# A change to a kernel

A Trainium2 kernel in raw Bass. Each change is traced through the code before it is run; then its result is given, and at the end why.

## The inputs

From the reference program:

~~~python
kernel_name = 'mk_flamingo_gated_d1_seqx_r4_8d9d30'
~~~

The reference program's inputs, by name, type and shape:

~~~text
x: float32 [2, 1024, 256]
ctx_1024: float32 [2, 77, 256]
mask_BxS_ff1: float32 [2, 1024]
mask_BxS2_ik0: int32 [2, 77]
g_xattn: float32 [1]
g_ffn: float32 [1]
L0_xattn_Ws: float32 [256, 256]
L0_xattn_W: float32 [256, 256]
L0_xattn_w: float32 [256, 1]
L0_xattn_b: float32 [1, 256]
L0_xattn_Wcw: float32 [1, 256]
L0_xattn_bcw: float32 [1]
L0_xattn_Wcb: float32 [1, 256]
L0_xattn_bcb: float32 [1]
L0_ffn_router_w: float32 [8, 256]
L0_ffn_w1: float32 [8, 1024, 256]
L0_ffn_w2: float32 [8, 256, 1024]
~~~

## The kernel

This version passes the check below. Parts that the changes do not touch are left out, as marked.

~~~python
from contextlib import ExitStack
import concourse.bass as bass
from concourse import mybir
ALU = mybir.AluOpType
ACT = mybir.ActivationFunctionType
AX = mybir.AxisListType
F32 = mybir.dt.float32
I32 = mybir.dt.int32
U32 = mybir.dt.uint32
P = 128
B, S, D, T = 2, 1024, 256, 77
E, H = 8, 1024
DC, HC = D // P, H // P
NTOK = B * S
QT = 512
NQ, TPQ = NTOK // QT, QT // P
CG = 4
RS = -(-T // CG)
TP = RS * CG
NBLK = RS * DC
HB = 4
# ... lines 22 to 24 left out
TABLES = (5, 6, 8)
BASE = (0, 5, 11, 19)
SURE = 19
def worst_case():
    lost = {0}
    for n, q, base in zip(TABLES, (1, 2, 3), BASE):
        after = set()
# ... lines 32 to 41 left out
    return SURE + max((2 * NTOK - P * SURE + w + E * (P - 1)) // P for w in lost)
NT = worst_case()
NT_LAST = NT - SURE
TABLES = TABLES + (NT_LAST,)
CAP = NTOK + P
PADROW = E * CAP
NROWS = PADROW + P
# ... lines 49 to 56 stand in the diff
    def __call__(self, ins, first=None):
        self.n += 1
# ... lines 59 to 65 stand in the diff
    with ExitStack() as ctx:
        def sb(name, shape, dt=F32):
            return ctx.enter_context(nc.sbuf_tensor(name, shape, dt))
        def sem(name):
            return ctx.enter_context(nc.semaphore(name))
        w1_st = sb("w1_st", [P, 2, DC, H])
        w2_sb = sb("w2_sb", [P, E, HC, D])
        featT = sb("featT", [P, DC, NQ, QT])
        hbuf = sb("hbuf", [P, HB, CG, QT])
        x_res = sb("x_res", [P, TPQ, D])
        text = sb("text", [P, DC * (D + B * TP)])
        rows = sb("rows", [P, TPQ, ROW])
        W_sb = sb("W_sb", [P, DC, D])
        sc = sb("sc", [P, TPQ, TP])
        tmp = sb("tmp", [P, 2, TPQ, TP])
        rhoT = tmp[:].rearrange("p a t c -> p (a t c)")[:, 0:QT]
        ident = sb("ident", [P, P])
        before = sb("before", [P, P])
        ones = sb("ones", [P, P])
        wpad = sb("wpad", [P, DC, 64])
        txtb = sb("txtb", [P, DC, B, TP])
        cwb = sb("cwb", [P, B, 2, TP])
        mneg = sb("mneg", [P, B, TP])
        cols = sb("cols", [P, 4, DC])
# ... lines 90 to 94 left out
        mv = sb("mv", [P, NTOK // P, 2])
        var = sb("var", [P, TPQ])
        rstd = sb("rstd", [P, NTOK // P])
# ... lines 98 to 128 left out
        full_i = sb("full_i", [P, E], I32)
# ... lines 130 to 144 left out
        tab_e = sb("tab_e", [P, NT], I32)
        tab_r = sb("tab_r", [P, NT], I32)
        tab_o = sb("tab_o", [P, NT, E])
        pad_r = sb("pad_r", [P, E], I32)
        pad = sb("pad", [P, ROW])
# ... lines 150 to 159 stand in the diff
        ctx_sb = text[:, DC * D:DC * (D + B * TP)].rearrange("p (c t) -> p c t", c=DC)
        wrep = x_res[:].rearrange("p t d -> p (t d)")[:, 0:2 * DC * P].rearrange("p (k c m) -> p k c m", k=2, c=DC)
        mask_i = sc[:, 0:B, :].bitcast(I32)
        xn = rows[:, :, 0:D]
        scratch = nc.dram_tensor("row_scratch", [NROWS, ROW], F32, kind="Internal").ap()
        def bank(name, n=1):
            return ctx.enter_context(nc.psum_tensor(name, [P, n * 512], F32))
        rho = [bank("rho0"), bank("rho1")]
        misc = [bank("misc0"), bank("misc1")]
        h_ps = bank("h_ps", 2)
        lg_bank = bank("lg_bank")
        y_bank = bank("y_bank")
# ... lines 172 to 177 stand in the diff
        fill_in = sem("fill_in")
        pads_in = sem("pads_in")
        pool_const = sem("pool_const")
# ... lines 181 to 183 left out
        setup_sb = sem("setup_sb")
# ... lines 185 to 191 left out
        xn_ok = sem("xn_ok")
        xnT_ps_ok = sem("xnT_ps_ok")
        xnT_sb_ok = sem("xnT_sb_ok")
        feat_ps_ok = sem("feat_ps_ok")
        feat_sb_ok = sem("feat_sb_ok")
        sum_ok = sem("sum_ok")
# ... lines 198 to 207 left out
        x1_out = sem("x1_out")
# ... lines 209 to 219 left out
        xs_in = [sem("xs_in" + str(n)) for n in range(4)]
        w1_in = [sem("w1_in0"), sem("w1_in1")]
        xsT_ok = sem("xsT_ok")
        h_ps_ok = sem("h_ps_ok")
        hg_ok = sem("hg_ok")
        meta_ok = sem("meta_ok")
        y_ps_ok = sem("y_ps_ok")
        y_ok = sem("y_ok")
        added = sem("added")
        N_CONST = 4
        POOL_CONSTS = 11
        DVE_CONSTS = 5
        x_rows = x.rearrange("b s d -> (b s) d").rearrange("(t p) d -> p t d", p=P)
        out_rows = out.rearrange("(t p) d -> p t d", p=P)
        PE_P = {13 * k + d: (k + 1, s) for k in range(NQ - 1)
                for d, s in ((1, "turn"), (4, "project0"), (6, "project1"), (7, "route"))}
        PE_P[0] = (0, "route")
        DVE_P = {13 * k + d: (k + 1, s) for k in range(NQ - 1)
                 for d, s in ((0, "stats"), (3, "norm"), (6, "turned"), (9, "projected0"), (11, "projected1"))}
        DVE_P[38] = (NQ - 1, "routed")
        PE_S = {4: "count"}
        ACT_S = [{}, {(1, 2): "exp", (3, 0): "tanh", (5, 2): "exp_router"},
                 {(2, 1): "exp", (4, 0): "tanh", (6, 1): "exp_router"},
# ... lines 243 to 254 stand in the diff
        for name, places in (("up0", UP), ("up1", tuple(u + 2 for u in UP)), ("down0", DOWN), ("down1", tuple(d + 2 for d in DOWN))):
            for i, g in enumerate(places):
                if g < LAST:
                    PE_TILE.setdefault(g, []).append((name, i))
        ACT_TILE = {g: i for i, g in enumerate(GELU) if g < LAST}
        DVE_TILE = {}
        for name, places in (("x", XOUT), ("y", YOUT)):
# ... lines 262 to 280 stand in the diff
            sp.dma_start(W_sb[:], W.rearrange("(c p) e -> p c e", p=P)).then_inc(W_in, 16)
            sp.dma_start(mask_i[:, :, 0:T], mask.partition_broadcast(P)).then_inc(consts_in, 16)
# ... lines 283 to 289 stand in the diff
            sp.wait_ge(pool_const, POOL_CONSTS)
            sp.dma_start(scratch[PADROW:NROWS, :], pad[:]).then_inc(fill_in, 16)
            def res_load(q):
                if q == 0:
                    sp.wait_ge(setup_ps, 4)
                else:
                    sp.wait_ge(x1_out, 16 * q)
                    sp.wait_ge(x2_ok, q)
                sp.dma_start(x_res[:], x_rows[:, TPQ * q:TPQ * (q + 1), :]).then_inc(xres_in, 16)
            def x1_store(q):
                sp.wait_ge(x1_ok, q + 1)
                sp.dma_start(out_rows[:, TPQ * q:TPQ * (q + 1), :], x_res[:]).then_inc(x1_out, 16)
            def pads(nth):
                sp.wait_ge(padrow_ok, nth + 1)
# ... lines 304 to 326 stand in the diff
                for i in tiles:
                    xs_load(i, i % 4)
            def weights_of(*tiles):
# ... lines 330 to 393 stand in the diff
            g.memset(negh[:], -0.5).then_inc(pool_const, 1)
            g.memset(ident[:], 0.0).then_inc(pool_const, 1)
            g.memset(ones[:], 1.0).then_inc(pool_const, 1)
            pool.wait_ge(pool_const, 3)
            g.affine_select(out=ident[:], in_=ident[:], compare_op=ALU.not_equal, fill=1.0, base=0,
                            pattern=[[-1, P]], channel_multiplier=1).then_inc(pool_const, 1)
            g.affine_select(out=before[:], in_=ones[:], compare_op=ALU.is_gt, fill=0.0, base=0,
                            pattern=[[1, P]], channel_multiplier=-1).then_inc(pool_const, 1)
            g.iota(tokid[:], pattern=[[P, NTOK // P]], base=0, channel_multiplier=1).then_inc(pool_const, 1)
            g.iota(iota8[:], pattern=[[1, E]], base=0, channel_multiplier=0,
                   allow_small_or_imprecise_dtypes=True).then_inc(pool_const, 1)
            g.iota(iotan[:], pattern=[[1, NT_LAST]], base=0, channel_multiplier=0,
                   allow_small_or_imprecise_dtypes=True).then_inc(pool_const, 1)
            g.memset(pad[:], 0.0).then_inc(pool_const, 1)
            g.iota(iota16[:], pattern=[[0, 2], [1, E]], base=0, channel_multiplier=0,
                   allow_small_or_imprecise_dtypes=True).then_inc(pool_const, 1)
            pool.wait_ge(pool_const, 9)
            g.iota(pad[:, D:D + 1].bitcast(I32), pattern=[[0, 1]], base=NTOK,
                   channel_multiplier=1).then_inc(pool_const, 1)
            pool.wait_ge(pool_const, POOL_CONSTS)
            pool.dma_start(out[NTOK:NTOK + P, :], pad[:, 0:D]).then_inc(added, 16)
            for q in range(NQ):
                pool.wait_ge(var1_ok, q + 1)
                g.tensor_tensor(rstd[:, TPQ * q:TPQ * (q + 1)], var[:], negh[:], ALU.pow).then_inc(rstd1_ok, 1)
# ... lines 418 to 420 left out
            def scatter(q):
                pool.wait_ge(pool_const, POOL_CONSTS)
                if q:
                    for i in range(BASE[q] - 4, BASE[q]):
                        pool.wait_ge(xs_in[i % 4], 80 * (i // 4 + 1))
                pool.wait_ge(rows_ok, q + 1)
                for t in range(TPQ):
                    for k in range(2):
# ... lines 429 to 474 stand in the diff
                if m:
                    h = hbuf[:, k % HB, 0:m, :]
                    ins = s.activation(h, h, ACT.Tanh)
                    if m == n:
                        ins.then_inc(h_ok, 1)
                    if (k, at) in ACT_S[q]:
                        settle(ACT_S[q][k, at], q - 1)
                for j in range(m, n):
                    ins = s.activation(hbuf[:, k % HB, j, :], featT[:, c, q, :],
                                       ACT.Tanh, bias=txtb[:, c, bb, CG * r + j:CG * r + j + 1])
                    at += 1
                    if j == n - 1:
                        ins.then_inc(h_ok, 1)
                    if (k, at) in ACT_S[q]:
                        settle(ACT_S[q][k, at], q - 1)
            def settle(step, q):
                if step == "exp":
                    act.wait_ge(shifted_ok, q + 1)
                    s.activation(sc[:], sc[:], ACT.Exp).then_inc(exp_ok, 1)
                elif step == "tanh":
                    act.wait_ge(ws_ok, q + 1)
                    s.activation(wt[:], ws[:], ACT.Tanh).then_inc(wt_ok, 1)
                elif step == "exp_router":
                    act.wait_ge(pick_ok, q + 1)
# ... lines 499 to 505 stand in the diff
                for k in range(NBLK):
                    tanh_block(q, k, q // 2)
                    if NBLK * q + k in ACT_TILE:
                        i = ACT_TILE[NBLK * q + k]
                        gelu(i, i % 2)
            gelu(13, 1)
            settle("exp", NQ - 1)
# ... lines 513 to 551 stand in the diff
                    e = int(step[-1])
                    pe.wait_ge(xnT_sb_ok, DC * (q + 1))
                    for c in range(DC):
                        ins = t.matmul(misc[e][:], W_sb[:, c, e * P:(e + 1) * P], xnT[:, c, :],
                                       start=(c == 0), stop=(c == DC - 1))
                    ins.then_inc(feat_ps_ok, 1)
            def route(q):
                pe.wait_ge(xnT_sb_ok, DC * (q + 1))
                for n in range(TPQ):
                    at = (TPQ * q + n) * E
                    for c in range(DC):
                        ins = t.matmul(lg_bank[:, at:at + E], xnT[:, c, n * P:(n + 1) * P], rT[:, c, :],
                                       start=(c == 0), stop=(c == DC - 1))
                ins.then_inc(route_ps_ok, 1)
            def rho_block(q, k):
                r, c = k // DC, k % DC
                pe.wait_ge(h_ok, NBLK * q + k + 1)
                n = CG if r < RS - 1 else T - CG * (RS - 1)
                for j in range(n):
                    last = r == RS - 1 or (r == RS - 2 and j >= T - CG * (RS - 1))
                    ins = t.matmul(rho[q % 2][32 * j:32 * j + 32, :], wpad[:, c, 31 - r:63 - r], hbuf[:, k % HB, j, :],
                                   start=(k == 0), stop=(last and c == DC - 1), skip_group_check=True)
                ins.then_inc(h_used, 1)
            def settle(step, q):
                if step == "turn_scores":
                    pe.wait_ge(rhoT_ok, q + 1)
                    for n in range(TPQ):
                        ins = t.transpose(misc[0][:, n * P:(n + 1) * P], rhoT[:, n * P:(n + 1) * P], ident[:])
                    ins.then_inc(rho_ps_ok, 1)
                elif step == "count":
                    pe.wait_ge(pick_ok, q + 1)
                    m = pick[:, 2].rearrange("p t e -> p (t e)")
                    t.matmul(misc[1][:, 0:TPQ * E], before[:], m, start=True, stop=True)
                    t.matmul(misc[1][:, TPQ * E:2 * TPQ * E], ones[:], m, start=True,
                             stop=True).then_inc(count_ps_ok, 1)
            def up(i, par, count, half):
# ... lines 588 to 594 stand in the diff
                        ins = t.matmul(h_ps[:, k * P:(k + 1) * P],
                                       w1_st[:, par, c, k * P:(k + 1) * P], xsT[:, par, :, c, :],
                                       start=(c == 0), stop=(c == DC - 1))
                if half == 1:
                    ins.then_inc(h_ps_ok, 1)
# ... lines 600 to 606 stand in the diff
                                   start=(c == 0), stop=(c == HC - 1))
# ... lines 608 to 614 stand in the diff
                    settle("turn_scores", q - 1)
                for k in range(NBLK):
                    todo = PE_TILE.get(NBLK * q + k, ())
# ... lines 618 to 623 left out
                    if q == 0 and k in PE_P:
                        if k == 0:
                            pe.wait_ge(consts_in, 16 * N_CONST)
                        if PE_P[k][1] == "route":
                            route(PE_P[k][0])
                        else:
                            prepare(PE_P[k][1], PE_P[k][0])
                    if q and k in PE_S:
                        settle(PE_S[k], q - 1)
                    for name, i in todo:
                        if name in ("up0", "up1"):
# ... lines 635 to 649 stand in the diff
            gate_projections()
            quarter(0)
            pe.wait_ge(feat_sb_ok, DC * NQ)
            pe.wait_ge(w_in, 16 * E)
            for q in range(1, NQ):
                quarter(q)
            e = expert(12)
# ... lines 657 to 671 stand in the diff
        @block.vector
        def _(dve):
            v = nc.vector
            loaded = (consts_in, 16 * N_CONST)
            v.memset(wpad[:], 0.0).then_inc(dve_const, 1)
            ctx4 = ctx_sb.rearrange("p c (b t) -> p (c b) t", b=B)
            v.memset(ctx4[:, :, T:TP], 0.0).then_inc(dve_const, 1)
            v.memset(mneg[:, :, T:TP], FILL).then_inc(dve_const, 1)
            def constants():
                dve.wait_ge(consts_in, 16 * N_CONST)
                dve.wait_ge(dve_const, 1)
                for c in range(DC):
                    v.tensor_copy(wpad[:, c, 31:32], cols[:, 0, c:c + 1])
                v.tensor_scalar(mneg[:, :, 0:T], mask_i[:, :, 0:T], 1.0, NEG, ALU.subtract,
                                ALU.mult).then_inc(dve_const, 1)
                dve.wait_ge(pool_const, POOL_CONSTS)
                for k in range(2):
                    for c in range(DC):
                        ins = v.tensor_scalar(wrep[:, k, c, :], ones[:], cols[:, 2 + k, c:c + 1], None, ALU.mult)
                ins.then_inc(dve_const, 1)
                v.tensor_scalar(region[:], iota8[:], float(CAP), None, ALU.mult)
# ... lines 693 to 713 stand in the diff
                        ins = v.bn_aggr(mv[:, TPQ * q + n, :], stats[:, n, :])
                    ins.then_inc(mv_ok, 1)
                    dve.wait_ge(mv_ok, q + 1)
                    v.tensor_scalar(var[:], mv[:, TPQ * q:TPQ * (q + 1), 1], EPS, None, ALU.add).then_inc(var1_ok, 1)
                elif step == "norm":
# ... lines 719 to 727 stand in the diff
                    v.tensor_copy(lg_n[:].rearrange("p t e -> p (t e)"), lg_bank[:, 0:NTOK // P * E]).then_inc(route_ok, 1)
                    dve.wait_ge(route_ok, 1)
# ... lines 730 to 742 stand in the diff
                    ins = v.tensor_scalar(hbuf[:, k % HB, j:j + 1, :], featT[:, c, q:q + 1, :],
                                          txtb[:, c, bb, CG * r + j:CG * r + j + 1], None, ALU.add)
                ins.then_inc(sum_ok, 1)
            link = Link(dve, s_link, 0)
            tlink = Link(dve, r_link, 0)
            def settle(step, q, bb):
                def wide(a, n, axis=2):
                    shape = list(a.shape)
                    shape.insert(axis, n)
                    return a.unsqueeze(axis).to_broadcast(shape)
                if step == "scores_out":
                    dve.wait_ge(h_used, NBLK * (q + 1))
                    v.tensor_copy(rhoT, rho[q % 2][:]).then_inc(rhoT_ok, 1)
                elif step == "mask":
                    dve.wait_ge(rho_ps_ok, q + 1)
                    scores = misc[0][:].rearrange("p (n j r) -> p n r j", n=TPQ, j=CG)[:, :, 0:RS, :]
                    m = wide(mneg[:, bb if isinstance(bb, int) else bass.ds(bb, 1), :].rearrange(
                        "p (r j) -> p r j" if isinstance(bb, int) else "p o (r j) -> p (o r) j", j=CG), TPQ, 1)
                    link(v.tensor_tensor(sc[:].rearrange("p n (r j) -> p n r j", j=CG), scores, m, ALU.add))
                    link(v.tensor_reduce(mx[:], sc[:], AX.X, ALU.max))
                    v.tensor_tensor(sc[:], sc[:], wide(mx[:], TP), ALU.subtract).then_inc(shifted_ok, 1)
# ... lines 764 to 775 left out
                elif step == "affine":
                    at = slice(TPQ * q, TPQ * (q + 1))
# ... lines 778 to 849 left out
            def ranks(q):
# ... lines 851 to 865 left out
                tlink(v.scalar_tensor_tensor(place_at[:, E:2 * E], shift[:], float(P), start[:], ALU.mult, ALU.add))
            def table(q):
                n, at = TABLES[q], BASE[q]
# ... lines 869 to 872 left out
                v.scalar_tensor_tensor(what[:, 0, 0:n, :], tile_no, float(P),
                                       place_at[:].unsqueeze(1).to_broadcast(whole), ALU.mult, ALU.add)
                tlink(v.tensor_tensor(owns[:, 0, 0:n, :], owns[:, 0, 0:n, :], owns[:, 1, 0:n, :], ALU.subtract))
                v.tensor_tensor(what[:, 0, 0:n, :], what[:, 0, 0:n, :], owns[:, 0, 0:n, :], ALU.mult)
                v.tensor_tensor(tab_o[:, at:at + n, :], owns[:, 0, 0:n, 0:E], owns[:, 0, 0:n, E:2 * E], ALU.add)
                tlink(v.tensor_tensor(what[:, 1, 0:n, :], owns[:, 0, 0:n, :],
                                      iota16[:].unsqueeze(1).to_broadcast(whole), ALU.mult))
                tlink(v.tensor_reduce(tabf[:, :, 0:n], what[:, :, 0:n, :], AX.X, ALU.add))
                v.tensor_scalar(tab_r[:, at:at + n], tabf[:, 0, 0:n], float(PADROW), None, ALU.add)
                v.tensor_copy(tab_e[:, at:at + n], tabf[:, 1, 0:n]).then_inc(table_ok, 1)
                if q < NQ - 1:
                    v.tensor_tensor(length[:], end[:], first[:], ALU.subtract)
                    tlink(v.tensor_scalar(taken[:], first[:], -1.0, float(n), ALU.mult, ALU.add))
                    tlink(v.scalar_tensor_tensor(taken[:], taken[:], 0.0, length[:], ALU.max, ALU.min))
# ... lines 887 to 911 stand in the diff
                        for step in DVE_S[k]:
# ... lines 913 to 976 stand in the diff
    from concourse.bass_utils import run_bass_kernel_spmd
    a = {k: np.ascontiguousarray(v) for k, v in inputs.items()}
    def column(v):
        return v.reshape(DC, P).T
    laid = {
        "x": a["x"],
        "ctxT": a["ctx_1024"].transpose(2, 0, 1).reshape(DC, P, B, T).transpose(1, 0, 2, 3).reshape(P, DC * B, T),
        "mask": a["mask_BxS2_ik0"],
        "columns": np.stack([column(a["L0_xattn_" + n]) for n in ("w", "b", "Wcw", "Wcb")], axis=1),
# ... lines 986 to 989 left out
        "w2": a["L0_ffn_w2"].transpose(2, 0, 1).reshape(HC, P, E, D).transpose(1, 2, 0, 3),
# ... lines 991 to 1001 left out
~~~

## The check

Each version is built for the chip and then run in the instruction-level simulator with its race detector on. The run must end, and the outputs must be finite and agree with the reference within bounds. A version can fail by a data race, a semaphore race, a deadlock, NaN or inf, wrong values, a read of memory that it has not written, or a refusal by the build. The simulator fills memory that was never written with NaN and refuses most reads of bytes that still belong to an earlier tile.

## Change 1, to the kernel above

~~~diff
--- before.py
+++ after.py
@@ -49,8 +49,6 @@
 META = 1 + E
 ROW = D + META
 P_LINKS = 1
-def in_register(eng, value):
-    return value if isinstance(value, int) else eng.to_reg(value)
 class Link:
     def __init__(self, eng, sem, base):
         self.eng, self.sem, self.base, self.n = eng, sem, base, 0
@@ -59,7 +57,6 @@
         ins.then_inc(self.sem, 1)
         value = self.base + self.n
         if first:
-            value = in_register(self.eng, value)
             self.eng.wait_ge(*first)
         self.eng.wait_ge(self.sem, value)
 def flamingo_moe(nc, x, ctxT, mask, columns, scalars, Ws, W, router, w1, w2, out):
@@ -150,10 +147,10 @@
         xs = sb("xs", [P, 4, 4, 2 * 32])
         xmeta = sb("xmeta", [P, 4, META])
         xsT = sb("xsT", [P, 2, 4, DC, 32])
-        meta = sb("meta", [P, 4, 2])
+        meta = sb("meta", [P, 8, 2])
         gates = sb("gates", [P, 2, E])
         hgT = sb("hgT", [P, 2, HC, P])
-        y_sb = sb("y_sb", [P, 2, D])
+        y_sb = sb("y_sb", [P, 4, D])
         xp = hgT[:, 1].rearrange("p c d -> p (c d)").rearrange("p (t d) -> p t d", t=TPQ)
         xnT = hgT[:, 0].rearrange("p c d -> p (c d)").rearrange("p (c k) -> p c k", c=DC)
         Ws_sb = text[:, 0:DC * D].rearrange("p (c d) -> p c d", c=DC)
@@ -172,6 +169,7 @@
         y_ps = y_bank[:, 0:D]
         consts_in = sem("consts_in")
         x_in = sem("x_in")
+        x0_in = [sem("x0_in0"), sem("x0_in1")]
         text_in = sem("text_in")
         W_in = sem("W_in")
         w_in = sem("w_in")
@@ -243,12 +241,11 @@
                  {(2, 1): "exp", (4, 0): "tanh", (6, 1): "exp_router"}]
         DVE_S = {3: ("scores_out",), 4: ("mask",), 5: ("gates",), 6: ("affine",), 7: ("scale", "top2", "x2"),
                  8: ("place",), 10: ("x1",), 12: ("ranks",), 14: ("table",)}
-        UP = (57, 65, 73, 81, 89, 101, 108, 115, 122, 129, 136, 143, 150, 157)
+        UP = (53, 60, 67, 74, 82, 100, 107, 114, 121, 128, 135, 142, 149, 156)
         EARLY = len(UP)
-        TURN = (54,) + tuple(u + 3 for u in UP[:4]) + (98,) + tuple(u + 3 for u in UP[5:])
-        DOWN = tuple(u + 4 for u in UP[1:5]) + (97,) + tuple(u + 4 for u in UP[6:] + (157,))
-        GELU = tuple(u + 6 - (u == 115) for u in UP)
-        XOUT = tuple(t + 4 for t in TURN)
+        DOWN = tuple(u + 4 for u in UP[1:5]) + (90,) + tuple(u + 4 for u in UP[6:])
+        GELU = tuple(u + 6 for u in UP)
+        XOUT = tuple(u + (2 if i in BASE else 0) for i, u in enumerate(UP)) + (157,)
         YOUT = tuple(d + 7 for d in DOWN)
         LAST = NQ * NBLK
         PE_TILE = {}
@@ -262,19 +259,17 @@
             for i, g in enumerate(places):
                 if g < LAST:
                     DVE_TILE.setdefault(g, []).append((name, i))
-        assert [sum(g < LAST for g in at) for at in (UP, DOWN, GELU, XOUT, YOUT)] == [14, 12, 13, 14, 11]
-        DIRECT0 = range(0, NBLK, 3)
+        assert [sum(g < LAST for g in at) for at in (UP, DOWN, GELU, XOUT, YOUT)] == [14, 12, 13, 15, 11]
+        DIRECT0 = range(2, NBLK, 6)
         def summed(q, k):
             n = CG if k // DC < RS - 1 else T - CG * (RS - 1)
             if q == 0:
-                return n, n - (1 if n == CG and k in DIRECT0 else 0)
+                return n, 0 if k < DC else n - (1 if n == CG and k in DIRECT0 else 0)
             return n, n - (3 if k < 6 else 1 if k < 14 else 0)
-        QUADS = (NT - 1 - (SURE + 1)) // 4
-        LOOP_END = SURE + 1 + 4 * QUADS
         block = ctx.enter_context(nc.Block())
         @block.sync
         def _(sp):
-            sp.dma_start(xp, x_rows[:, 0:TPQ, :]).then_inc(x_in, 16)
+            sp.dma_start(xp[:, 0:2], x_rows[:, 0:2, :]).then_inc(x0_in[0], 16)
             sp.dma_start(Ws_sb, Ws.rearrange("(c p) e -> p c e", p=P)).then_inc(text_in, 16)
             sp.dma_start(ctx_sb.rearrange("p c (b t) -> p (c b) t", b=B)[:, :, 0:T], ctxT).then_inc(text_in, 16)
             sp.dma_start(cols[:], columns).then_inc(consts_in, 16)
@@ -283,7 +278,7 @@
             sp.dma_start(gs[:], scalars.partition_broadcast(P)).then_inc(consts_in, 16)
             sp.dma_start(rT[:], router).then_inc(consts_in, 16)
             for q in range(1, NQ):
-                sp.wait_ge(xn_ok, q)
+                sp.wait_ge(xn_ok, TPQ * q)
                 sp.dma_start(xp, x_rows[:, TPQ * q:TPQ * (q + 1), :]).then_inc(x_in, 16)
             for e in range(E):
                 sp.dma_start(w2_sb[:, e], w2[:, e]).then_inc(w_in, 16)
@@ -304,23 +299,23 @@
                 for e in range(E):
                     r = sp.value_load(pad_r[0:1, e:e + 1], min_val=0, max_val=NROWS - P)
                     sp.dma_start(scratch[bass.ds(r, P), :], pad[:]).then_inc(pads_in, 16)
-            def settled(q):
+            def tabled(q):
                 sp.wait_ge(table_ok, q + 1)
+            def there(q):
                 sp.wait_ge(pads_in, 16 * E * (q + 1))
                 sp.wait_ge(scattered, 16 * 2 * TPQ * (q + 1))
-                sp.wait_ge(x1_out, 16 * (q + 1))
             def xs_load(i, slot4):
-                if not (isinstance(i, int) and i < 4):
-                    sp.wait_ge(meta_ok, 2 * i - 6)
-                r = sp.value_load(tab_r[0:1, bass.ds(i, 1)], min_val=0, max_val=NROWS - P)
+                if i >= 4:
+                    sp.wait_ge(meta_ok, 2 * (i - 4) + 2)
+                r = sp.value_load(tab_r[0:1, i:i + 1], min_val=0, max_val=NROWS - P)
                 src = scratch[bass.ds(r, P), 0:D].rearrange("(a j) (b k) -> b j a k", j=32, b=4)
                 for b in range(4):
                     sp.dma_start(xs[32 * b:32 * b + 32, slot4],
                                  src[b]).then_inc(xs_in[slot4], 16)
                 sp.dma_start(xmeta[:, slot4, :], scratch[bass.ds(r, P), D:ROW]).then_inc(xs_in[slot4], 16)
             def w1_load(i, par):
-                e = sp.value_load(tab_e[0:1, bass.ds(i, 1)], min_val=0, max_val=E - 1)
-                if not (isinstance(i, int) and i < 2):
+                e = sp.value_load(tab_e[0:1, i:i + 1], min_val=0, max_val=E - 1)
+                if i >= 2:
                     sp.wait_ge(hg_ok, i - 1)
                 sp.dma_start(w1_st[:, par], w1[:, bass.ds(e, 1)].rearrange("p o c m -> p (o c) m")).then_inc(w1_in[par], 16)
             def rows_of(*tiles):
@@ -330,64 +325,56 @@
                 for i in tiles:
                     w1_load(i, i % 2)
             res_load(0)
+            pads(0)
             x1_store(0)
+            tabled(0)
+            weights_of(0, 1)
+            sp.wait_ge(fill_in, 16)
+            there(0)
+            rows_of(0, 1, 2, 3)
             res_load(1)
-            pads(0)
-            sp.wait_ge(fill_in, 16)
-            settled(0)
-            rows_of(0)
-            weights_of(0)
-            rows_of(1)
-            weights_of(1)
-            rows_of(2, 3)
             weights_of(2)
             rows_of(4)
             weights_of(3, 4)
+            pads(1)
             x1_store(1)
+            tabled(1)
+            weights_of(5, 6)
+            there(1)
+            rows_of(5, 6, 7)
             res_load(2)
-            pads(1)
-            settled(1)
-            rows_of(5)
-            weights_of(5)
-            rows_of(6)
-            weights_of(6)
-            rows_of(7, 8)
+            rows_of(8)
             weights_of(7)
             rows_of(9)
             weights_of(8)
             rows_of(10)
             weights_of(9, 10)
+            pads(2)
             x1_store(2)
+            tabled(2)
+            weights_of(11)
+            there(2)
+            rows_of(11, 12, 13, 14)
+            weights_of(12)
             res_load(3)
-            pads(2)
-            settled(2)
-            rows_of(11)
-            weights_of(11)
-            rows_of(12)
-            weights_of(12)
-            rows_of(13)
+            rows_of(15)
             weights_of(13)
-            rows_of(14, 15)
+            rows_of(16)
             weights_of(14)
-            rows_of(16, 17)
-            weights_of(15)
-            rows_of(18)
-            weights_of(16, 17)
+            rows_of(17, 18)
+            weights_of(15, 16, 17)
             pads(3)
             weights_of(18)
             x1_store(3)
-            settled(3)
-            rows_of(SURE)
-            rows_of(SURE + 1)
-            weights_of(SURE)
-            with sp.Fori(0, QUADS) as n:
-                for u in range(1, 5):
-                    xs_load(SURE + 1 + u + 4 * n, (SURE + 1 + u) % 4)
-                    w1_load(SURE + u + 4 * n, (SURE + u) % 2)
-            for i in range(LOOP_END, NT):
-                if i < NT - 1:
-                    rows_of(i + 1)
+            tabled(3)
+            weights_of(19)
+            there(3)
+            rows_of(19, 20, 21)
+            for i in range(20, NT):
                 weights_of(i)
+                if i + 2 < NT:
+                    rows_of(i + 2)
+            sp.wait_ge(x1_out, 16 * NQ)
         @block.gpsimd
         def _(pool):
             g = nc.gpsimd
@@ -429,46 +416,49 @@
                         g.indirect_dma_start(
                             out=scratch, out_offset=bass.IndirectOffsetOnAxis(ap=slot[:, k, t:t + 1], axis=0),
                             in_=rows[:, t, :], in_offset=None).then_inc(scattered, 16)
-            def add(i, slot4):
-                y_count, add_count = in_register(pool, i + 1), in_register(pool, 16 * (i + 1))
-                pool.wait_ge(pool_const, POOL_CONSTS)
-                pool.wait_ge(y_ok, y_count)
-                pool.wait_ge(added, add_count)
+            def add(i):
+                if i in BASE:
+                    pool.wait_ge(x1_out, 16 * (BASE.index(i) + 1))
+                pool.wait_ge(y_ok, i + 1)
+                pool.wait_ge(added, 16 * (i + 1))
                 g.indirect_dma_start(
-                    out=out, out_offset=bass.IndirectOffsetOnAxis(ap=meta[:, slot4, 0:1].bitcast(I32), axis=0),
-                    in_=y_sb[:, slot4 % 2, :], in_offset=None, compute_op=ALU.add).then_inc(added, 16)
+                    out=out, out_offset=bass.IndirectOffsetOnAxis(ap=meta[:, i % 8, 0:1].bitcast(I32), axis=0),
+                    in_=y_sb[:, i % 4, :], in_offset=None, compute_op=ALU.add).then_inc(added, 16)
             root(0)
             scatter(0)
-            add(0, 0)
-            add(1, 1)
+            add(0)
+            add(1)
+            add(2)
             root(1)
             scatter(1)
-            for i in range(2, 6):
-                add(i, i % 4)
+            add(3)
+            add(4)
+            add(5)
+            add(6)
             root(2)
-            add(6, 2)
             scatter(2)
-            for i in range(7, 12):
-                add(i, i % 4)
+            for i in range(7, 13):
+                add(i)
             root(3)
-            add(12, 0)
-            add(13, 1)
+            add(13)
             scatter(3)
-            for i in range(14, SURE + 1):
-                add(i, i % 4)
-            with pool.Fori(0, QUADS) as n:
-                for u in range(1, 5):
-                    add(SURE + u + 4 * n, (SURE + u) % 4)
-            for i in range(LOOP_END, NT):
-                add(i, i % 4)
+            for i in range(14, NT):
+                add(i)
             pool.wait_ge(added, 16 * (NT + 1))
         @block.scalar
         def _(act):
             s = nc.scalar
+            act.dma_start(xp[:, 2:4], x_rows[:, 2:4, :]).then_inc(x0_in[1], 16)
             act.wait_ge(consts_in, 16 * N_CONST)
             s.activation(tg[:], gs[:, 0:2], ACT.Tanh).then_inc(gate_t, 1)
+            act.wait_ge(xnT_ps_ok, DC)
+            s.activation(xnT[:, 1, :], misc[1][:], ACT.Copy).then_inc(xnT_sb_ok, 1)
+            act.wait_ge(setup_sb, DC)
             def tanh_block(q, k, bb):
-                act.wait_ge(sum_ok, NBLK * q + k + 1)
+                if q == 0 and k < DC:
+                    act.wait_ge(feat_sb_ok, k + 1)
+                else:
+                    act.wait_ge(sum_ok, NBLK * q + k + 1 - DC)
                 n, m = summed(q, k)
                 r, c = k // DC, k % DC
                 at = 0
@@ -499,7 +489,7 @@
                     s.activation(dl[:], dl[:], ACT.Exp).then_inc(rexp_ok, 1)
             def gelu(i, par):
                 act.wait_ge(h_ps_ok, i + 1)
-                if not (isinstance(i, int) and i < 2):
+                if i >= 2:
                     act.wait_ge(y_ps_ok, i - 1)
                 s.activation(hgT[:, par].rearrange("p c k -> p (c k)"), h_ps[:], ACT.Gelu).then_inc(hg_ok, 1)
             for q in range(NQ):
@@ -513,39 +503,38 @@
             settle("tanh", NQ - 1)
             gelu(14, 0)
             settle("exp_router", NQ - 1)
-            for i in range(15, SURE + 1):
-                gelu(i, i % 2)
-            with act.Fori(0, QUADS) as n:
-                for u in range(1, 5):
-                    gelu(SURE + u + 4 * n, (SURE + u) % 2)
-            for i in range(LOOP_END, NT):
+            for i in range(15, NT):
                 gelu(i, i % 2)
         @block.tensor
         def _(pe):
             t = nc.tensor
+            pe.wait_ge(pool_const, 4)
+            for n in range(10):
+                t.matmul(rho[1][:, 0:P], ident[:], ident[:], start=True, stop=True)
             pe.wait_ge(text_in, 16 * 2)
             pe.wait_ge(dve_const, 2)
             for e in range(DC):
                 for c in range(DC):
-                    ins = t.matmul(misc[0][:, e * B * TP:(e + 1) * B * TP], Ws_sb[:, c, e * P:(e + 1) * P],
+                    ins = t.matmul(h_ps[:, e * B * TP:(e + 1) * B * TP], Ws_sb[:, c, e * P:(e + 1) * P],
                                    ctx_sb[:, c, :], start=(c == 0), stop=(c == DC - 1))
                 ins.then_inc(setup_ps, 1)
             def gate_projections():
                 pe.wait_ge(dve_const, DVE_CONSTS)
                 for k in range(2):
                     for c in range(DC):
-                        ins = t.matmul(h_ps[:, k * B * TP:(k + 1) * B * TP], wrep[:, k, c, :],
+                        ins = t.matmul(h_ps[:, 512 + k * B * TP:512 + (k + 1) * B * TP], wrep[:, k, c, :],
                                        ctx_sb[:, c, :], start=(c == 0), stop=(c == DC - 1))
                     ins.then_inc(setup_ps, 1)
             def prepare(step, q):
                 if step == "turn":
-                    pe.wait_ge(xn_ok, q + 1)
-                    for c in range(DC):
-                        if q:
-                            pe.wait_ge(feat_sb_ok, DC * (q - 1) + c + 1)
-                        for n in range(TPQ):
+                    for n in range(TPQ):
+                        pe.wait_ge(xn_ok, TPQ * q + n + 1)
+                        for c in range(DC):
+                            if q and n == 0:
+                                pe.wait_ge(feat_sb_ok, DC * (q - 1) + c + 1)
                             ins = t.transpose(misc[c][:, n * P:(n + 1) * P], xn[:, n, c * P:(c + 1) * P], ident[:])
-                        ins.then_inc(xnT_ps_ok, 1)
+                            if n == TPQ - 1:
+                                ins.then_inc(xnT_ps_ok, 1)
                 else:
                     if q == 0:
                         pe.wait_ge(W_in, 16)
@@ -588,7 +577,7 @@
                 if half == 0:
                     pe.wait_ge(w1_in[par], 16 * count)
                     pe.wait_ge(xsT_ok, i + 1)
-                    if not (isinstance(i, int) and i == 0):
+                    if i:
                         pe.wait_ge(hg_ok, i)
                 for k in range(HC // 2 * half, HC // 2 * (half + 1)):
                     for c in range(DC):
@@ -600,7 +589,7 @@
             def down(i, par, half, e):
                 if half == 0:
                     pe.wait_ge(hg_ok, i + 1)
-                    if not (isinstance(i, int) and i == 0):
+                    if i:
                         pe.wait_ge(y_ok, i)
                 for c in range(HC // 2 * half, HC // 2 * (half + 1)):
                     ins = t.matmul(y_ps, hgT[:, par, c, :], w2_sb[:, bass.ds(e, 1), c, :],
@@ -608,7 +597,7 @@
                 if half == 1:
                     ins.then_inc(y_ps_ok, 1)
             def expert(i):
-                return pe.value_load(tab_e[0:1, bass.ds(i, 1)], min_val=0, max_val=E - 1)
+                return pe.value_load(tab_e[0:1, i:i + 1], min_val=0, max_val=E - 1)
             def quarter(q):
                 e = None
                 if q:
@@ -635,15 +624,13 @@
                             up(i, i % 2, i // 2 + 1, int(name[-1]))
                         else:
                             down(i, i % 2, int(name[-1]), e)
-            def step(i, slot4, count, late=lambda: None):
-                par = slot4 % 2
+            def step(i, late=lambda: None):
                 e = expert(i - 1)
-                up(i, par, count, 0)
-                up(i, par, count, 1)
+                up(i, i % 2, i // 2 + 1, 0)
+                up(i, i % 2, i // 2 + 1, 1)
                 late()
-                down(i - 1, 1 - par, 0, e)
-                down(i - 1, 1 - par, 1, e)
-            pe.wait_ge(setup_sb, DC)
+                down(i - 1, (i - 1) % 2, 0, e)
+                down(i - 1, (i - 1) % 2, 1, e)
             prepare("turn", 0)
             prepare("project0", 0)
             prepare("project1", 0)
@@ -657,15 +644,10 @@
             down(12, 0, 0, e)
             settle("turn_scores", NQ - 1)
             down(12, 0, 1, e)
-            step(14, 2, 8)
-            step(15, 3, 8, late=lambda: settle("count", NQ - 1))
-            for i in range(16, SURE + 1):
-                step(i, i % 4, i // 2 + 1)
-            with pe.Fori(0, QUADS) as n:
-                for u in range(1, 5):
-                    step(SURE + u + 4 * n, (SURE + u) % 4, 2 * n + (SURE + u) // 2 + 1)
-            for i in range(LOOP_END, NT):
-                step(i, i % 4, i // 2 + 1)
+            step(14)
+            step(15, late=lambda: settle("count", NQ - 1))
+            for i in range(16, NT):
+                step(i)
             e = expert(NT - 1)
             down(NT - 1, (NT - 1) % 2, 0, e)
             down(NT - 1, (NT - 1) % 2, 1, e)
@@ -693,21 +675,26 @@
                 v.memset(cum[:, 0, :], 0.0)
                 v.memset(worked[:], 0.0)
                 v.memset(grain[:, 0:E], float(P))
+            def text_bias():
+                dve.wait_ge(consts_in, 16 * N_CONST)
                 dve.wait_ge(setup_ps, DC)
                 for e in range(DC):
                     v.tensor_scalar(txtb[:, e].rearrange("p b t -> p (b t)"),
-                                    misc[0][:, e * B * TP:(e + 1) * B * TP], cols[:, 1, e:e + 1], None,
+                                    h_ps[:, e * B * TP:(e + 1) * B * TP], cols[:, 1, e:e + 1], None,
                                     ALU.add).then_inc(setup_sb, 1)
             def gate_projections():
                 dve.wait_ge(setup_ps, DC + 2)
                 for k in range(2):
-                    v.tensor_copy(cwb[:, :, k, :], h_ps[:, k * B * TP:(k + 1) * B * TP]
+                    v.tensor_copy(cwb[:, :, k, :], h_ps[:, 512 + k * B * TP:512 + (k + 1) * B * TP]
                                   .rearrange("p (b t) -> p b t", b=B)).then_inc(setup_sb, 1)
             def prepare(step, q):
                 link = Link(dve, p_link, P_LINKS * q)
                 if step == "stats":
-                    dve.wait_ge(x_in, 16 * (q + 1))
+                    if q:
+                        dve.wait_ge(x_in, 16 * q)
                     for n in range(TPQ):
+                        if q == 0 and n % 2 == 0:
+                            dve.wait_ge(x0_in[n // 2], 16)
                         ins = v.bn_stats(stats[:, n, :], xp[:, n, :])
                     link(ins)
                     for n in range(TPQ):
@@ -719,9 +706,8 @@
                     dve.wait_ge(rstd1_ok, q + 1)
                     for n in range(TPQ):
                         m = TPQ * q + n
-                        ins = v.tensor_scalar(xn[:, n, :], xp[:, n, :], mv[:, m, 0:1], rstd[:, m:m + 1],
-                                              ALU.subtract, ALU.mult)
-                    ins.then_inc(xn_ok, 1)
+                        v.tensor_scalar(xn[:, n, :], xp[:, n, :], mv[:, m, 0:1], rstd[:, m:m + 1],
+                                              ALU.subtract, ALU.mult).then_inc(xn_ok, 1)
                     v.tensor_tensor(std[:, TPQ * q:TPQ * (q + 1)], var[:], rstd[:, TPQ * q:TPQ * (q + 1)], ALU.mult)
                 elif step == "routed":
                     dve.wait_ge(route_ps_ok, NQ)
@@ -730,13 +716,16 @@
                 elif step == "turned":
                     for c in range(DC):
                         dve.wait_ge(xnT_ps_ok, DC * q + c + 1)
-                        v.tensor_copy(xnT[:, c, :], misc[c][:]).then_inc(xnT_sb_ok, 1)
+                        if q or c == 0:
+                            v.tensor_copy(xnT[:, c, :], misc[c][:]).then_inc(xnT_sb_ok, 1)
                 else:
                     e = int(step[-1])
                     dve.wait_ge(feat_ps_ok, DC * q + e + 1)
                     v.tensor_copy(featT[:, e, q, :], misc[e][:]).then_inc(feat_sb_ok, 1)
             def sum_block(q, k, bb):
                 r, c = k // DC, k % DC
+                if q == 0 and k < DC:
+                    return
                 if NBLK * q + k >= HB:
                     dve.wait_ge(h_used, NBLK * q + k + 1 - HB)
                 for j in range(summed(q, k)[1]):
@@ -887,25 +876,24 @@
                     tlink(v.tensor_tensor(taken[:], taken[:], grain[:], ALU.mult))
                     tlink(v.tensor_tensor(worked[:], worked[:], taken[:, 0:E], ALU.add))
                     tlink(v.tensor_tensor(worked[:], worked[:], taken[:, E:2 * E], ALU.add))
-            def x_out(i, slot4, count):
-                dve.wait_ge(xs_in[slot4], 80 * count)
-                if not (isinstance(i, int) and i < 2):
+            def x_out(i):
+                dve.wait_ge(xs_in[i % 4], 80 * (i // 4 + 1))
+                if i >= 2:
                     dve.wait_ge(h_ps_ok, i - 1)
-                v.transpose(xsT[:, slot4 % 2].rearrange("p a c j -> p (a c j)"),
-                            xs[:, slot4].rearrange("p a k -> p (a k)")).then_inc(xsT_ok, 1)
-                if not (isinstance(i, int) and i < 4):
-                    dve.wait_ge(added, 16 * (i - 2))
-                v.tensor_copy(meta[:, slot4, 0:1], xmeta[:, slot4, 0:1])
-                v.tensor_tensor(gates[:, slot4 % 2], xmeta[:, slot4, 1:META],
-                                tab_o[:, bass.ds(i, 1), :].rearrange("p o e -> p (o e)"), ALU.mult).then_inc(meta_ok, 1)
+                v.transpose(xsT[:, i % 2].rearrange("p a c j -> p (a c j)"),
+                            xs[:, i % 4].rearrange("p a k -> p (a k)")).then_inc(xsT_ok, 1)
+                if i >= 8:
+                    dve.wait_ge(added, 16 * (i - 6))
+                v.tensor_copy(meta[:, i % 8, 0:1], xmeta[:, i % 4, 0:1])
+                v.tensor_tensor(gates[:, i % 2], xmeta[:, i % 4, 1:META], tab_o[:, i, :], ALU.mult).then_inc(meta_ok, 1)
                 dve.wait_ge(meta_ok, 2 * i + 1)
-                v.tensor_reduce(meta[:, slot4, 1:2], gates[:, slot4 % 2], AX.X, ALU.add).then_inc(meta_ok, 1)
-            def y_out(i, slot4):
+                v.tensor_reduce(meta[:, i % 8, 1:2], gates[:, i % 2], AX.X, ALU.add).then_inc(meta_ok, 1)
+            def y_out(i):
                 dve.wait_ge(y_ps_ok, i + 1)
                 dve.wait_ge(meta_ok, 2 * i + 2)
-                if not (isinstance(i, int) and i < 2):
-                    dve.wait_ge(added, 16 * i)
-                v.tensor_scalar(y_sb[:, slot4 % 2, :], y_ps, meta[:, slot4, 1:2], None, ALU.mult).then_inc(y_ok, 1)
+                if i >= 4:
+                    dve.wait_ge(added, 16 * (i - 2))
+                v.tensor_scalar(y_sb[:, i % 4, :], y_ps, meta[:, i % 8, 1:2], None, ALU.mult).then_inc(y_ok, 1)
             def quarter(q):
                 for k in range(NBLK):
                     if q and k in DVE_S:
@@ -913,64 +901,54 @@
                             settle(step, q - 1, (q - 1) // 2)
                     for name, i in DVE_TILE.get(NBLK * q + k, ()):
                         if name == "x":
-                            x_out(i, i % 4, i // 4 + 1)
+                            x_out(i)
                         else:
-                            y_out(i, i % 4)
+                            y_out(i)
                     sum_block(q, k, q // 2)
                     if q == 0:
-                        if k == 0:
-                            prepare("projected1", 0)
-                            dve.wait_ge(feat_sb_ok, DC)
                         if k == 4:
                             gate_projections()
                         if k in DVE_P:
                             prepare(DVE_P[k][1], DVE_P[k][0])
             prepare("stats", 0)
-            constants()
             prepare("norm", 0)
             prepare("turned", 0)
+            text_bias()
             prepare("projected0", 0)
+            prepare("projected1", 0)
+            constants()
             dve.wait_ge(setup_sb, DC)
-            dve.wait_ge(feat_sb_ok, 1)
+            dve.wait_ge(feat_sb_ok, DC)
             quarter(0)
             dve.wait_ge(feat_sb_ok, DC * NQ)
             for q in range(1, NQ):
                 quarter(q)
             settle("scores_out", 3, 1)
-            y_out(11, 3)
+            y_out(11)
+            x_out(15)
             settle("mask", 3, 1)
-            x_out(14, 2, 4)
+            y_out(12)
             settle("gates", 3, 1)
             settle("affine", 3, 1)
-            y_out(12, 0)
-            x_out(15, 3, 4)
+            x_out(16)
             settle("scale", 3, 1)
             settle("top2", 3, 1)
+            y_out(13)
             settle("x2", 3, 1)
-            y_out(13, 1)
             settle("place", 3, 1)
-            x_out(16, 0, 5)
+            y_out(14)
+            x_out(17)
             settle("x1", 3, 1)
             settle("ranks", 3, 1)
-            y_out(14, 2)
+            x_out(18)
+            y_out(15)
             settle("table", 3, 1)
-            x_out(17, 1, 5)
-            y_out(15, 3)
-            x_out(18, 2, 5)
-            y_out(16, 0)
-            x_out(19, 3, 5)
-            y_out(17, 1)
-            x_out(20, 0, 6)
-            y_out(18, 2)
-            with dve.Fori(0, QUADS) as n:
-                for u in range(1, 5):
-                    x_out(SURE + 1 + u + 4 * n, (SURE + 1 + u) % 4, n + (SURE + 1 + u) // 4 + 1)
-                    y_out(SURE - 1 + u + 4 * n, (SURE - 1 + u) % 4)
-            for i in range(LOOP_END, NT):
-                if i < NT - 1:
-                    x_out(i + 1, (i + 1) % 4, (i + 1) // 4 + 1)
-                y_out(i - 1, (i - 1) % 4)
-            y_out(NT - 1, (NT - 1) % 4)
+            y_out(16)
+            for i in range(19, NT):
+                x_out(i)
+                y_out(i - 2)
+            y_out(NT - 2)
+            y_out(NT - 1)
 def kernel(**inputs):
     import numpy as np
     import concourse.bacc as bacc
~~~

### Trace

1. The hunks, in order.
- `in_register` is removed.
- `meta` gets 8 slots, `y_sb` 4 (2 KiB more); `x0_in[0..1]` are new.
- New `UP`, `DOWN`, `GELU`, `XOUT`, `DIRECT0`; `summed(0, k<2)` gives m = 0.
- SP splits the first `xp` load and waits `xn_ok` at 4q. `settled` becomes `tabled` and `there`, without `x1_out`. The order changes and the loop is unrolled.
- Pool `add` waits `x1_out` at `BASE` tiles; new order.
- ACT loads `xp[:, 2:4]`, copies `misc[1]` to `xnT[:, 1]`, waits `setup_sb`, and shifts `sum_ok` by 2.
- PE gets ten warm-up matmuls into `rho[1]`. Setup moves to `h_ps` bank 0, gates to bank 1. `turn` runs n outer. The `setup_sb` wait goes.
- DVE gets `text_bias`, one `xn_ok` per tile, new slot waits and a new tail.

2. The assert. `DOWN` = 64, 71, 78, 86, 90, 111, 118 … 153, 160: 12 below 160. `GELU` = 59 … 155, 162: 13. `XOUT` = 55, 60, 67, 74, 82, 102, 107 … 135, 144, 149, 156, 157: 15. `YOUT` = 71, 78, 85, 93, 97, 118, 125 … 153, 160, 167: 11. All five counts match.

3. `xp` loads. Stats for n = 0 waits `x0_in[0]`, n = 2 waits `x0_in[1]`, one DMA each at 16. `x_in` now counts only q = 1..3, so `16 * q` fits. The reload waits `xn_ok` 4, 8, 12, the last norm of the previous quarter.

4. Is `ident` ready without the `setup_sb` wait? PE waits `pool_const` 4. Pool counts three memsets, waits 3, and the fourth increment is the `affine_select` on `ident`. Could `before` supply the fourth? The Trainium skill, GPSIMD Engine Reference, says an instruction completes when all eight cores finish, and TensorE: Matmul & The Clock Gate says each Q7 is strict FIFO, so completions keep order. `before` and `ones` reach PE through `dve_const` 5, raised after DVE waits `pool_const` 11. The warm-up leaves written-bits set in `rho[1]`; `rho_block(1, 0)` has `start=(k == 0)` on all four quadrants and clears them.

5. `h_ps`. B·TP = 160, so setup covers 0:320 (bank 0) and gates 512:832 (bank 1). `text_bias` reads after `setup_ps` 2. The gate matmuls wait `dve_const` 5, later in DVE order and in the other bank. `up(0)` waits `xsT_ok` 1, raised at block 55, long after both reads.

6. `turn` and `xnT_sb_ok`. At n = 3, c = 0 raises `xnT_ps_ok` to 1 and c = 1 to 2. DVE reads `misc[0]` at 1, when PE has only `misc[1]` left; ACT reads `misc[1]` at 2. A Copy from PSUM to SBUF on ScalarE is legal. Two engines now raise `xnT_sb_ok`: can 2 be met without ACT? DVE's next increment needs `xnT_ps_ok` 3, which PE gives only after passing `wait_ge(xnT_sb_ok, 2)`. So 2 means both copies. DVE still waits `xnT_ps_ok` 2 outside the `if`, which guards `xn` against `norm(1)`.

7. Blocks 0 and 1. ACT waits `setup_sb` 2 for `txtb` and `feat_sb_ok` k+1 for `featT[:, k, 0]`, and writes `hbuf` slots 0 and 1 for the first time. DVE's first `sum_ok` is k = 2, and ACT waits 2+1−2 = 1; at g = 159 the count is 158 on both sides. At k = 38, n = 1, so m = 1 and `ins` exists. `wpad` reaches PE through `dve_const` 5.

8. Slots. `add(j)` completes at 16(j+2). `y_out(4)` waits 32 = `add(0)`, the reader of `y_sb` slot 0. `x_out(8)` waits 32 = `add(0)`, the reader of `meta` slot 0. `xs_load(4)` waits `meta_ok` 2, the end of `x_out(0)`. Pool waits `added` before each add, so one add is in flight at a time.

9. The `x1_out` wait taken out of `settled`. `add(0)`, `add(5)`, `add(11)`, `add(19)` wait 16, 32, 48, 64 before accumulating into that quarter's rows. `res_load(q)` still waits 16q, so stores never overlap on the semaphore. `tab_o` is written by `table` at 54, 94, 134, ahead of `x_out` at 55, 102, 144, with `tlink` waits after the write.

10. Cycles inside the quarters. `sum_block(g)` needs `h_used` g−3.
- PE `up0(0)` at 53 needs `x_out(0)` at 55, so `h_used` 51; PE has given at least 53. Tiles 5 (100/102) and 11 (142/144) have the same gap.
- `down0(4)` at 90 needs `y_out(3)` at 93, so `h_used` 89; PE has at least 90, and `down1(3)` ran at 88.
- `turn_scores` at 80 and 120 needs DVE at 83 and 123. `x_out(4)` needs `up1(2)` (69); `x_out(8)` needs `up1(6)` (109) and `add(0)`.
- `count` at 84 and 124 needs `top2` at 87 and 127, past `y_out(2)` at 85 and `y_out(6)` at 125, whose `down1` ran at 80 and 120.
- Pool reaches `root(1)` after `add(2)` and `root(2)` after `add(6)`, both fed by those same `y_out` calls. The line that waits on `root` is left out.
- `down0`/`down1` straddle 80 and 120 while `quarter` resets `e = None`; the lines that load `e` are left out.
- SP `weights_of(12)` needs `gelu(10)` at 141, ahead of `up0(12)` at 149.

11. The tail. `x_out(15)` needs `up1(13)` (158) and `add(7)`. `y_out(12)` needs `down1(12)`, after `turn_scores`; `add(12)` then frees `root(3)` before `scale`. `x_out(16)` needs `step(14)`, fed by `gelu(13)` and `x_out(14)`. `place` needs `count` in `step(15)`, whose weights follow rows 17 and 18 (`x_out(14)` done). `x_out(18)` needs `step(16)`, fed by `x_out(16)` and `gelu(15)`. `x_out(19)` needs SP past `weights_of(19)` (`gelu(17)`, from `step(17)`) and `there(3)` (`add(13)`, `scatter(3)`), all producible before it. In the loop `xs_load(i)` follows `weights_of(i-2)`, which needs `gelu(i-4)`. The last trip gives `y_out(NT-3)`, then NT−2 and NT−1 follow, so every add is fed.

12. `pads` moved ahead of `x1_store`. It still waits `padrow_ok`, `there(q)` waits `pads_in`, and `there(q-1)` precedes it on SP. The line raising `padrow_ok` is left out. The printed buffers total about 170 KiB, far from the limit.

13. No printed line gave a fault. The riskiest new access is ACT's copy of `misc[1]` into `xnT[:, 1]` on a semaphore shared with DVE, closed by `act.wait_ge(xnT_ps_ok, DC)` and `pe.wait_ge(xnT_sb_ok, DC * (q + 1))`. What stays open lies in left-out lines: `e` across a quarter edge, the wait on `root` and the raising of `padrow_ok`. The version is expected to pass.

Verdict before the run: it passes the check (chance of passing: 80 in 100).

### Result

The version passed the check.

## Why change 1 passed

A near version failed with a data race:

~~~text
PsumBankConflict: PSUM bank conflict (core 0): Activation READ(misc0) and the earlier DVE READ(misc0) both use PSUM bank 2, partitions 0-31, and nothing orders them: the earlier instruction is DVE instruction #32 and engine Activation is only synchronized with DVE instructions through #20.
Prior Instruction I-7928 : DVE TensorCopy wait:S[feat_ps_ok]>=1 out=[dt.float32@featT_set:[[4096, 128], [1, 512]]] in=[dt.float32@misc0_set:[[512, 128], [1, 512]]]  update:S[feat_sb_ok]++1
[cut]
~~~

From that version to this one:

~~~diff
--- before.py
+++ after.py
@@ -457,5 +457,5 @@
             def tanh_block(q, k, bb):
                 if q == 0 and k < DC:
-                    act.wait_ge(feat_ps_ok, k + 1)
+                    act.wait_ge(feat_sb_ok, k + 1)
                 else:
                     act.wait_ge(sum_ok, NBLK * q + k + 1 - DC)
@@ -471,5 +471,5 @@
                         settle(ACT_S[q][k, at], q - 1)
                 for j in range(m, n):
-                    ins = s.activation(hbuf[:, k % HB, j, :], featT[:, c, q, :] if q or k >= DC else misc[c][:],
+                    ins = s.activation(hbuf[:, k % HB, j, :], featT[:, c, q, :],
                                        ACT.Tanh, bias=txtb[:, c, bb, CG * r + j:CG * r + j + 1])
                     at += 1
@@ -915,7 +915,7 @@
             prepare("turned", 0)
             text_bias()
-            constants()
             prepare("projected0", 0)
             prepare("projected1", 0)
+            constants()
             dve.wait_ge(setup_sb, DC)
             dve.wait_ge(feat_sb_ok, DC)
~~~

The easiest break is the new direct path for blocks 0 and 1 of quarter 0, where `sum_block` returns early and ScalarE takes the projection itself. Here it reads `featT[:, c, q, :]` in SBUF after `act.wait_ge(feat_sb_ok, k + 1)`, the count raised by VectorE's `v.tensor_copy(featT[:, e, q, :], misc[e][:])`. Only VectorE reads the projection out of PSUM.

The near version waited `feat_ps_ok` and read `misc[c][:]`. VectorE's copy waits on the same count, so both engines start from one increment with nothing between them. The message names that copy: I-7928, `wait:S[feat_ps_ok]>=1`, `misc0` into `featT`, bank 2. The Activation instruction is cut; the only printed ScalarE read of `misc[0]` in that version is block 0's Tanh, with `c` = 0.

The rule comes from the Trainium skill, PSUM — Partial Sum Buffer: two engines on one bank and quadrant at once collide, reads against reads included, and the readers mostly get wrong data. The message reports such an unordered pair of reads on bank 2, partitions 0-31.

ScalarE's remaining read of `misc`, the Copy of `misc[1]`, runs beside VectorE's read of `misc[0]`, a different bank. VectorE's next read of `misc[1]` needs `feat_ps_ok` 2, which follows `pe.wait_ge(xnT_sb_ok, DC * (q + 1))`. On the chip this version is not run.

The trace in hindsight. Step 7 decided it by finding the `feat_sb_ok` k+1 wait before the `featT` read, but took it only as a data guard and did not say that reading `featT` instead of `misc[c]` keeps ScalarE off VectorE's bank. Step 13 ranked the `misc[1]` Copy as riskiest; the near version broke in the block 0 and 1 path.

Steps 10 and 12 rested on left-out lines: the load of `e` across blocks 80 and 120, the wait on `root`, and the raising of `padrow_ok`. The run settles these for the simulator only. Step 4's completion order on Pool is an inference from two pages, not run on a chip.

To carry over. When a change gives ScalarE work that VectorE did on a matmul result, check that the two engines' reads of one PSUM bank are ordered against each other; both waiting on the matmul's semaphore orders neither. Reading the SBUF copy behind the copy's own semaphore is the safe form here.
